# A change to a kernel

A Trainium2 kernel in Tile for eight cores. Each change is traced through the code before it is run; then its result is given, and at the end why.

## The inputs

From the reference program:

~~~python
kernel_name = 'mk_conv_seq_d2_conv_nchw128_r2_b4e403'
~~~

The reference program's inputs, by name, type and shape, before any split over the cores:

~~~text
x: bfloat16 [16, 64, 64, 64]
L0_conv_w1: bfloat16 [64, 64, 3, 3]
L0_conv_b1: bfloat16 [64]
L0_conv_w2: bfloat16 [64, 64, 3, 3]
L0_conv_b2: bfloat16 [64]
L1_conv_qkv_w: bfloat16 [192, 64]
L1_conv_o1_w: bfloat16 [64, 64]
L1_conv_o2_w: bfloat16 [64, 64]
L1_conv_kln_w: bfloat16 [8, 1, 8]
L1_conv_kln_b: bfloat16 [8, 1, 8]
L1_conv_vln_w: bfloat16 [8, 1, 8]
L1_conv_vln_b: bfloat16 [8, 1, 8]
~~~

## The kernel

This version passes the check below.

~~~python
import numpy as np
from concourse import mybir, bass
from concourse.masks import make_identity
from concourse.libnrt import PhysicalAddress, get_dma_mask_from_physical, logical_to_physical_core_id
ACTF = mybir.ActivationFunctionType
ALU = mybir.AluOpType
AX = mybir.AxisListType
BF = mybir.dt.bfloat16
F32 = mybir.dt.float32
ENG = mybir.EngineType
def input_shard_spec():
    return {"x": (("core_a", "core_b", "hbm"), None, None, None)}
def kernel(tc, ins, outs):
    nc = tc.nc
    out = outs[0]
    x = ins["x"]
    N = 4096
    idx = np.arange(128)
    eye = np.eye(128, dtype=np.float32)
    same = (idx[:, None] // 8 == idx[None, :] // 8).astype(np.float32)
    hm = (idx[:, None] % 64 // 8 == np.arange(8)[None, :]).astype(np.float32)
    gones = (idx[:, None] // 8 == np.arange(16)[None, :]).astype(np.float32)
    half = (idx[:, None] // 64 == idx[None, :] // 64).astype(np.float32)
    mats = nc.inline_tensor(np.concatenate([eye - same / 8.0, gones, half], axis=1).astype(np.float32))
    msk = nc.inline_tensor(np.concatenate([same[:, :64] / N, same[:, :64], hm], axis=1).astype(np.float32))
    with (
        tc.sbuf_pool(name="sb", bufs=1) as sb,
        tc.sbuf_pool(name="wk", bufs=2) as wk,
        tc.psum_pool(name="pp", bufs=1) as pp,
    ):
        zz = sb.tile([128, 512], BF, name="zz")
        nc.vector.memset(zz[:], 0.0)
        xs = [sb.tile([128, 34, 64], BF, name=f"xs{i}") for i in range(2)]
        nc.gpsimd.dma_start(out=xs[0][64:128, 0:18, :], in_=x[0][:, 31:49, :])
        ident = sb.tile([128, 128], BF, name="ident")
        make_identity(nc, ident[:])
        ident = ident[:]
        wn = sb.tile([128, 576], BF, name="wn")
        nc.sync.dma_start(out=wn[0:64, :], in_=ins["L0_conv_w1"].rearrange("o i a b -> o (i a b)"))
        nc.scalar.dma_start(out=wn[64:128, :], in_=ins["L0_conv_w2"].rearrange("o i a b -> o (i a b)"))
        nc.sync.dma_start(out=xs[0][0:64, 1:18, :], in_=x[0][:, 0:17, :])
        nc.sync.dma_start(out=xs[0][0:64, 18:34, :], in_=x[0][:, 17:33, :])
        nc.scalar.dma_start(out=xs[0][64:128, 18:33, :], in_=x[0][:, 49:64, :])
        nc.sync.dma_start(out=xs[1][0:64, 1:34, :], in_=x[1][:, 0:33, :])
        nc.sync.dma_start(out=xs[1][64:128, 0:33, :], in_=x[1][:, 31:64, :])
        warm = sb.tile([128, 1], F32, name="warm")
        nc.scalar.activation(warm[:], zz[:, 0:1], ACTF.Sqrt)
        bias_h = sb.tile([128, 2], BF, name="bias_h")
        for h in range(2):
            for j in range(2):
                nc.gpsimd.dma_start(out=bias_h[64 * h:64 * h + 64, j:j + 1], in_=ins[f"L0_conv_b{j + 1}"].rearrange("(a b) -> a b", b=1))
        mat = sb.tile([128, 272], BF, name="mat")
        nc.gpsimd.dma_start(out=mat[:], in_=mats[:])
        mk = sb.tile([128, 136], F32, name="mk")
        nc.gpsimd.dma_start(out=mk[:], in_=msk[:])
        qkvw = ins["L1_conv_qkv_w"].rearrange("(h t d) i -> t h d i", t=3, d=8)
        wvk = sb.tile([128, 2, 64], BF, name="wvk")
        lm = sb.tile([128, 2, 64], BF, name="lm")
        on2 = sb.tile([64, 2, 64], BF, name="on2")
        nc.gpsimd.dma_start(out=wvk[0:64, 0, :], in_=qkvw[2])
        nc.gpsimd.dma_start(out=wvk[64:128, 0, :], in_=qkvw[1])
        nc.gpsimd.dma_start(out=lm[0:64, 0, :], in_=ins["L1_conv_o1_w"][:, :])
        nc.gpsimd.dma_start(out=lm[64:128, 0, :], in_=qkvw[0])
        nc.gpsimd.dma_start(out=on2[:, 0, :], in_=ins["L1_conv_o2_w"][:, :])
        kb = sb.tile([64, 2, 64], BF, name="kb")
        for j, n in enumerate(("L1_conv_kln_w", "L1_conv_kln_b")):
            src = ins[n].rearrange("h a d -> a (h d)").broadcast_to((64, 64))
            nc.gpsimd.dma_start(out=kb[:, j, :], in_=src)
        colh = sb.tile([128, 2], BF, name="colh")
        for j, s in enumerate(("w", "b")):
            nc.gpsimd.dma_start(out=colh[0:64, j:j + 1], in_=ins[f"L1_conv_vln_{s}"].rearrange("h a d -> (h d) a"))
            nc.gpsimd.dma_start(out=colh[64:128, j:j + 1], in_=ins[f"L1_conv_kln_{s}"].rearrange("h a d -> (h d) a"))
        XT = [sb.tile([128, 34, 66], BF, name=f"XT{i}") for i in range(2)]
        T = [sb.tile([128, 66, 34], BF, name=f"T{i}") for i in range(2)]
        XF = [sb.tile([128, 32, 64], BF, name=f"XF{i}") for i in range(2)]
        OA = [sb.tile([128, 32, 64], BF, name=f"OA{i}") for i in range(2)]
        stage = [sb.tile([128, 8, 2048], BF, name=f"stage{i}") for i in range(2)]
        for i in range(2):
            nc.vector.memset(xs[i][0:64, 0:1, :], 0.0)
            nc.vector.memset(xs[i][64:128, 33:34, :], 0.0)
            for j in (0, 65):
                nc.vector.memset(XT[i][:, :, j:j + 1], 0.0)
                nc.vector.memset(T[i][:, j:j + 1, :], 0.0)
            nc.vector.memset(T[i][0:64, :, 0:1], 0.0)
            nc.vector.memset(T[i][64:128, :, 33:34], 0.0)
        MT = [sb.tile([128, 128], BF, name=f"MT{i}") for i in range(2)]
        o2bd = sb.tile([128, 128], BF, name="o2bd")
        nc.gpsimd.memset(o2bd[:], 0.0)
        rh = [sb.tile([128, 64], BF, name=f"rh{i}") for i in range(2)]
        centre_t = mat[:, 0:128]
        gones_t = mat[:, 128:144]
        half_t = mat[:, 144:272]
        W1 = sb.tile([128, 9, 64], BF, name="W1")
        W2 = sb.tile([128, 9, 64], BF, name="W2")
        bias = sb.tile([128, 2], F32, name="bias")
        nc.vector.tensor_copy(bias[:, 0:1], bias_h[:, 0:1])
        nc.vector.tensor_scalar(bias[:, 1:2], bias_h[:, 1:2], 1.0 / 3.0, None, op0=ALU.mult)
        def one(tag, shape, dt=F32):
            return pp.tile([128, *shape], dt, name=f"p{tag}", tag=f"p{tag}")
        def pair(n, shape):
            return [one(f"{n}{h}", shape) for h in "ab"]
        def small(n, shape, dt=F32):
            return one(f"s{n}", shape, dt)
        def spin(t, n):
            for _ in range(n):
                nc.tensor.matmul(t[:], zz[:, 0:128], zz[:], start=True, stop=True)
        def weights():
            pz = one("2a", [512])
            spin(pz, 6)
            for n, a, b in ((0, 0, 5), (1, 5, 9)):
                pw = small(n, [8, 128], BF)
                for t in range(a, b):
                    for c in range(2):
                        nc.tensor.transpose(pw[64 * c:64 * c + 64, t - a, :], wn[:, t:t + 568:9], ident)
                nc.scalar.copy(W1[:, a:b, :], pw[:, 0:b - a, 0:64])
                nc.vector.tensor_scalar(W2[:, a:b, :], pw[:, 0:b - a, 64:128], 1.0 / 3.0, None, op0=ALU.mult)
            nc.vector.tensor_copy(XT[1][:, :, 1:65], xs[1][:])
            for t in (wvk, lm, on2):
                nc.gpsimd.tensor_copy(t[:, 1, :], t[:, 0, :])
        nc.vector.tensor_copy(XT[0][:, 0:18, 1:65], xs[0][:, 0:18, :])
        nc.vector.tensor_copy(XT[0][:, 18:34, 1:65], xs[0][:, 18:34, :])
        b1 = bias[:, 0:1]
        b2 = bias[:, 1:2]
        TAPS = (3, 4, 5, 6, 7, 8, 0, 1, 2)
        def conv1(i, row, rows, n, mid=None):
            ps = pair(n, [16, 32])
            for k, t in enumerate(TAPS):
                if mid and k == 6:
                    mid()
                dy, dx = divmod(t, 3)
                for r in range(2):
                    for c in range(2):
                        nc.tensor.matmul(
                            ps[r][64 * c:64 * c + 64, 0:rows, :],
                            W1[64 * r:64 * r + 64, t, :],
                            XT[i][64 * r:64 * r + 64, row + dy:row + dy + rows, 32 * c + dx:32 * c + dx + 32],
                            start=(k == 0), stop=(k == 8),
                        )
            return lambda: conv1_out(i, row, rows, ps)
        def conv1_out(i, row, rows, ps):
            for r in range(2):
                lo = 32 * r + row + 1
                for o, s, cs, ci, co in (
                    (0, 0, 128, slice(0, 32), slice(1, 33)),
                    (0, 64, 64, slice(0, 1), slice(33, 34)),
                    (64, 0, 64, slice(31, 32), slice(0, 1)),
                ):
                    dst = T[i][o:o + cs, lo:lo + rows, co]
                    src = ps[r][s:s + cs, 0:rows, ci]
                    if r == 0:
                        nc.scalar.activation(dst, src, ACTF.Relu, bias=b1[s:s + cs], scale=1.0)
                    else:
                        nc.vector.tensor_scalar(dst, src, b1[s:s + cs], 0.0, op0=ALU.add, op1=ALU.max)
        def conv2_mm(i, n, row, rows, res, mid=None):
            ps = [one(t, [16, 32]) for t in n] if isinstance(n, tuple) else pair(n, [16, 32])
            if res:
                for r in range(2):
                    for c in range(2):
                        nc.tensor.matmul(ps[r][64 * c:64 * c + 64, 0:rows, :], ident[:, 64 * c:64 * c + 64], XT[i][:, row + 1:row + 1 + rows, 32 * r + 1:32 * r + 33], start=True, stop=False)
            for k, t in enumerate(TAPS):
                dy, dx = divmod(t, 3)
                if mid and k in mid:
                    mid[k]()
                for r in range(2):
                    for c in range(2):
                        lo = 32 * c + row + dy
                        nc.tensor.matmul(
                            ps[r][64 * c:64 * c + 64, 0:rows, :],
                            W2[64 * r:64 * r + 64, t, :],
                            T[i][64 * r:64 * r + 64, lo:lo + rows, dx:dx + 32],
                            start=(k == 0 and not res), stop=(k == 8),
                        )
            return ps
        def conv2(i, row, rows, n):
            conv2_out(i, row, rows, conv2_mm(i, n, row, rows, False))
        def conv2_out(i, row, rows, ps, res=False):
            lo = row + 1
            for r in range(2):
                xv = XT[i][:, lo:lo + rows, 32 * r + 1:32 * r + 33]
                if res:
                    nc.scalar.activation(xv, ps[r][:, 0:rows, :], ACTF.Identity, bias=b2, scale=1.0)
                    continue
                nc.vector.scalar_tensor_tensor(out=xv, in0=ps[r][:, 0:rows, :], scalar=b2, in1=xv, op0=ALU.add, op1=ALU.add)
            if row == 0:
                nc.vector.tensor_copy(XT[i][0:64, 33, 1:65], XT[i][64:128, 1, 1:65])
            if row + rows == 32:
                nc.vector.tensor_copy(XT[i][64:128, 0, 1:65], XT[i][0:64, 32, 1:65])
        def conv_last(i, n, row, rows, res=False):
            conv_last_out(i, row, rows, conv2_mm(i, n, row, rows, res), res)
        def conv_last_out(i, row, rows, ps, res=False):
            late = []
            for r in range(2):
                dst = XF[i][:, row:row + rows, 32 * r:32 * r + 32]
                src = ps[r][:, 0:rows, :]
                if not res:
                    xv = XT[i][:, row + 1:row + 1 + rows, 32 * r + 1:32 * r + 33]
                    nc.vector.scalar_tensor_tensor(out=xv, in0=src, scalar=b2, in1=xv, op0=ALU.add, op1=ALU.add)
                    late.append((dst, xv))
                elif r == 0 or res == 2:
                    nc.scalar.activation(dst, src, ACTF.Relu, bias=b2, scale=1.0)
                else:
                    nc.vector.tensor_scalar(dst, src, b2, 0.0, op0=ALU.add, op1=ALU.max)
            for dst, xv in late:
                nc.vector.tensor_scalar(dst, xv, 0.0, None, op0=ALU.max)
        def piece(i, conv, row, rows, n):
            if conv == 5:
                conv_last(i, n, row, rows)
            elif conv % 2 == 0:
                conv1(i, row, rows, n)()
            else:
                conv2(i, row, rows, n)
        def conv_round(i, rnd, n):
            conv, k = divmod(rnd, 2)
            piece(i, conv, 16 * k, 16, n)
        WVK = sb.tile([128, 128], BF, name="WVK")
        O1T = sb.tile([128, 64], BF, name="O1T")
        WQT = sb.tile([128, 64], BF, name="WQT")
        QB = sb.tile([128, 64], BF, name="QB")
        KD = sb.tile([128, 64], BF, name="KD")
        GT = sb.tile([128, 64], BF, name="GT")
        XQ = sb.tile([128, 2048], BF, name="XQ")
        Q = sb.tile([128, 64], F32, name="Q")
        WW = sb.tile([64, 64], F32, name="WW")
        BK = sb.tile([64, 64], BF, name="BK")
        rhc = sb.tile([128, 64], BF, name="rhc")
        col = sb.tile([128, 3], F32, name="col")
        bvm = sb.tile([64, 64], BF, name="bvm")
        def l1_setup(part):
            if part == 0:
                p = small(0, [128])
                nc.tensor.matmul(p[:], wvk[:].rearrange("p a b -> p (a b)"), centre_t, start=True, stop=True)
                nc.scalar.copy(WVK[:], p[:])
                p = small(1, [64])
                nc.tensor.matmul(p[:], on2[:].rearrange("p a b -> p (a b)"), ident[0:64, 0:64], start=True, stop=True)
                nc.scalar.copy(o2bd[0:64, 0:64], p[0:64, :])
                nc.scalar.copy(o2bd[64:128, 64:128], p[64:128, :])
            elif part == 1:
                p = small(0, [64])
                lmf = lm[:].rearrange("p a b -> p (a b)")
                nc.tensor.matmul(p[:], lmf[0:64], ident[0:64, 0:64], start=True, stop=True)
                nc.scalar.copy(O1T[:], p[:])
                nc.gpsimd.tensor_copy(QB[0:64, :], O1T[0:64, :])
                p = small(1, [64])
                nc.tensor.matmul(p[:], lmf[64:128], ident[64:128, 64:128], start=True, stop=True)
                nc.scalar.copy(WQT[:], p[:])
                nc.gpsimd.tensor_copy(col[:, 0:2], colh[:])
                nc.gpsimd.tensor_scalar(col[:, 2:3], col[:, 0:1], 1.0 / N, None, op0=ALU.mult)
                for j, dst in ((0, WW), (1, BK)):
                    nc.gpsimd.tensor_tensor(dst[:], kb[:, j, :], mk[0:64, 0:64], op=ALU.mult)
                    nc.gpsimd.tensor_scalar(dst[:], dst[:], col[0:64, 0:1], None, op0=ALU.mult)
                nc.gpsimd.tensor_scalar(bvm[:], mk[0:64, 64:128], col[0:64, 1:2], None, op0=ALU.mult)
                nc.gpsimd.tensor_copy(rhc[0:64, :], ident[0:64, 0:64])
            else:
                p = small(1, [64])
                nc.tensor.matmul(p[64:128, :], bvm[:], O1T[0:64, :], start=True, stop=True)
                nc.scalar.copy(Q[64:128, :], p[64:128, :])
                nc.gpsimd.tensor_copy(QB[64:128, :], Q[64:128, :])
                nc.gpsimd.tensor_scalar(KD[64:128, :], ident[64:128, 64:128], col[64:128, 1:2], None, op0=ALU.mult)
                nc.gpsimd.tensor_scalar(rhc[64:128, :], Q[64:128, :], col[64:128, 1:2], None, op0=ALU.mult)
        S, SQ, PK, SD, RR = {}, {}, {}, {}, {}
        def xchunk(i, q):
            return XF[i][:, 8 * q:8 * q + 8, :].rearrange("p a b -> p (a b)")
        def kv_cm(i, q, n, defer=False):
            xf = xchunk(i, q)
            cm = [one(t, [512]) for t in n] if isinstance(n, tuple) else pair(n, [512])
            for h in range(2):
                for c in range(2):
                    nc.tensor.matmul(cm[h][64 * c:64 * c + 64], WVK[64 * h:64 * h + 64, 64 * c:64 * c + 64], xf[64 * h:64 * h + 64, :], start=True, stop=True)
            sq = [wk.tile([128, 512], BF, name="sq", tag="sq", bufs=6) for _ in range(2)]
            SQ[i, q] = sq
            def square(h):
                nc.scalar.activation(sq[h][:], cm[h][:], ACTF.Square)
            if defer:
                return square
            square(0)
            square(1)
        def kv_pk(i, q, n, dve=(0, 0)):
            xf = xchunk(i, q)
            pk = [one(t, [4, 128]) for t in n] if isinstance(n, tuple) else pair(n, [4, 128])
            for s in range(4):
                for h in range(2):
                    for c in range(2):
                        m = 2 * s + c
                        nc.tensor.matmul(pk[h][64 * c:64 * c + 64, s, :], xf[64 * h:64 * h + 64, 64 * m:64 * m + 64], WVK[64 * h:64 * h + 64, :], start=True, stop=True)
            st = S[i, q]
            PK[i, q] = pk
            for h in range(2):
                if dve is None:
                    continue
                if dve[h]:
                    nc.vector.tensor_copy(st[:, 4 * h:4 * h + 4, 0:64], pk[h][:, :, 0:64])
                else:
                    nc.scalar.copy(st[:, 4 * h:4 * h + 4, 0:64], pk[h][:, :, 0:64])
        def kv_tok(i, q, n, dve=False):
            xf = xchunk(i, q)
            pk = [one(t, [4, 128]) for t in n] if isinstance(n, tuple) else pair(n, [4, 128])
            for s in range(4):
                for h in range(2):
                    for c in range(2):
                        m = 2 * s + c
                        nc.tensor.matmul(pk[h][64 * c:64 * c + 64, s, :], xf[64 * h:64 * h + 64, 64 * m:64 * m + 64], WVK[64 * h:64 * h + 64, :], start=True, stop=True)
            st = wk.tile([128, 8, 144], BF, name="st", tag="st", bufs=4)
            S[i, q] = st
            sqt = wk.tile([128, 128, 8], BF, name="sqt", tag="sqt", bufs=2)
            PK[i, q] = pk
            dst = [sqt[:, 64 * h:64 * h + 64, :].rearrange("p a d -> p (a d)") for h in range(2)]
            def by_dve():
                kv = [st[:, 4 * h:4 * h + 4, 0:128] for h in range(2)]
                for h in range(2):
                    nc.vector.tensor_copy(kv[h], pk[h][:])
                for h in range(2):
                    nc.vector.tensor_tensor(dst[h].rearrange("p (a b) -> p a b", a=4), kv[h], kv[h], op=ALU.mult)
                return lambda: tok_tree(i, q, sqt)
            if dve:
                return by_dve
            for h in range(2):
                nc.scalar.activation(dst[h], pk[h][:].rearrange("p a b -> p (a b)"), ACTF.Square)
            tok_tree(i, q, sqt)
        def tok_tree(i, q, sqt):
            a1 = wk.tile([128, 128, 4], F32, name="a1", tag="a1", bufs=2)
            nc.gpsimd.tensor_tensor(a1[:], sqt[:, :, 0:4], sqt[:, :, 4:8], op=ALU.add)
            a2 = wk.tile([128, 128, 2], F32, name="a2", tag="a2", bufs=2)
            nc.gpsimd.tensor_tensor(a2[:], a1[:, :, 0:2], a1[:, :, 2:4], op=ALU.add)
            ssq = wk.tile([128, 8, 16], F32, name="ssq", tag="ssq", bufs=2)
            nc.gpsimd.tensor_tensor(ssq[:].rearrange("p a (b o) -> p (a b) o", o=1), a2[:, :, 0:1], a2[:, :, 1:2], op=ALU.add)
            SQ[i, q] = ssq
        def tok_copy(i, q, dve=False):
            for h in range(2):
                cp = nc.vector.tensor_copy if dve and h else nc.scalar.copy
                cp(S[i, q][:, 4 * h:4 * h + 4, 0:128], PK[i, q][h][:])
        def tok_norm(i, q, defer=False, eng=None):
            return kv_norm(i, q, S[i, q], SQ[i, q][:], eng, defer)
        def kv_ss(i, q, n, eng=None, defer=False):
            eng = eng or nc.vector
            ssp = one(n, [8, 16])
            for h in range(2):
                for s in range(4):
                    nc.tensor.matmul(ssp[:, 4 * h + s, :], SQ[i, q][h][:, 128 * s:128 * s + 128], gones_t, start=True, stop=True)
            st = wk.tile([128, 8, 144], BF, name="st", tag="st", bufs=4)
            S[i, q] = st
            return kv_norm(i, q, st, ssp[:], eng, defer)
        def v_copy(i, q):
            for h in range(2):
                v_half(i, q, h, 64)
        def v_half(i, q, h, n):
            nc.scalar.copy(S[i, q][:, 4 * h:4 * h + 4, 0:n], PK[i, q][h][:, :, 0:n])
        def kv_norm(i, q, st, ss, eng=None, defer=False):
            eng = eng or nc.vector
            sd = wk.tile([128, 8, 16], F32, name="sd", tag="sd", bufs=4)
            SD[i] = sd
            nc.scalar.activation(sd[:], ss, ACTF.Sqrt, scale=1.0 / 7.0)
            sde = wk.tile([128, 8, 16], F32, name="sde", tag="sde", bufs=4)
            pr = wk.tile([128, 8, 8], F32, name="pr", tag="pr", bufs=4)
            rr = wk.tile([128, 8, 8], F32, name="rr", tag="rr", bufs=4)
            def scales(part=2):
                if part != 1:
                    eng.tensor_scalar(sde[:], sd[:], 1e-5, None, op0=ALU.add)
                if part == 0:
                    return
                eng.tensor_tensor(pr[:], sde[:, :, 0:8], sde[:, :, 8:16], op=ALU.mult)
            def recip():
                nc.vector.reciprocal(rr[:], pr[:])
            def cols(act=False):
                if act:
                    nc.scalar.copy(st[:, :, 136:144], sde[:, :, 0:8])
                else:
                    nc.gpsimd.tensor_copy(st[:, :, 136:144], sde[:, :, 0:8])
                nc.gpsimd.tensor_tensor(st[:, :, 128:136], rr[:], sde[:, :, 8:16], op=ALU.mult)
            RR[i, q] = rr
            if defer:
                return recip, cols, scales
            scales()
            recip()
            cols()
        def kv_k(i, q, pool=None):
            st, pk, rr = S[i, q], PK.get((i, q)), RR[i, q]
            if pool:
                kk = st[:, :, 64:128].rearrange("p g (h d) -> p g h d", d=8)
                pool.tensor_tensor(kk, kk, rr[:].rearrange("p g (h o) -> p g h o", o=1).broadcast_to((128, 8, 8, 8)), op=ALU.mult)
                return
            for h in range(2):
                k_half(i, q, h)
        def k_half(i, q, h, pool=False):
            st, rr = S[i, q], RR[i, q]
            g = slice(4 * h, 4 * h + 4)
            dst = st[:, g, 64:128]
            src = dst if pool else PK[i, q][h][:, :, 64:128]
            (nc.gpsimd if pool else nc.vector).tensor_tensor(
                dst.rearrange("p g (h d) -> p g h d", d=8),
                src.rearrange("p g (h d) -> p g h d", d=8),
                rr[:, g, :].rearrange("p g (h o) -> p g h o", o=1).broadcast_to((128, 4, 8, 8)),
                op=ALU.mult,
            )
        R = {}
        def r_chunk(i, q):
            if q == 0:
                R[i] = one("1b" if i else "s1", [80])
            for g in range(8):
                st = S[i, q]
                nc.tensor.matmul(R[i][:], st[:, g, 0:128], st[:, g, 64:144], start=(q == 0 and g == 0), stop=(q == 3 and g == 7))
        MM = {}
        def mix_a(i, last):
            Rt = R[i]
            t1 = wk.tile([64, 64], BF, name="t1", tag="t1")
            sv = wk.tile([128, 1], F32, name="sv", tag="sv")
            j8 = wk.tile([128, 8], F32, name="j8", tag="j8")
            o1s = wk.tile([64, 64], BF, name="o1s", tag="o1s")
            if last is not None:
                nc.scalar.activation(warm[:], last, ACTF.Gelu)
            nc.vector.scalar_tensor_tensor(out=j8[0:64], in0=Rt[0:64, 64:72], scalar=1.0, in1=mk[0:64, 128:136], op0=ALU.mult, op1=ALU.mult, accum_out=sv[0:64, 0:1])
            nc.vector.scalar_tensor_tensor(out=j8[64:128], in0=Rt[64:128, 72:80], scalar=col[64:128, 2:3], in1=mk[64:128, 128:136], op0=ALU.mult, op1=ALU.mult, accum_out=sv[64:128, 0:1])
            nc.vector.tensor_tensor(t1[:], Rt[0:64, 0:64], WW[:], op=ALU.mult)
            nc.vector.tensor_scalar(o1s[:], O1T[0:64, :], sv[0:64, 0:1], None, op0=ALU.mult)
            MM[i] = t1, o1s, sv
        def mix_g(i):
            t1, o1s, sv = MM[i]
            G = small(0, [64])
            nc.tensor.matmul(G[64:128, :], t1[:], O1T[0:64, :], start=True, stop=False)
            nc.tensor.matmul(G[64:128, :], BK[:], o1s[:], start=False, stop=True)
            nc.vector.scalar_tensor_tensor(out=rh[i][64:128, :], in0=Q[64:128, :], scalar=sv[64:128, 0:1], in1=G[64:128, :], op0=ALU.mult, op1=ALU.add)
        def mix_b(i):
            Mp = small(1, [2, 64])
            lmf = lm[:].rearrange("p a b -> p (a b)")
            nc.tensor.matmul(Mp[:], lmf, rhc[:].rearrange("p (o c) -> p o c", o=1).broadcast_to((128, 2, 64)), start=True, stop=False)
            nc.tensor.matmul(Mp[:], lmf[64:128], rh[i][64:128].rearrange("p (o c) -> p o c", o=1).broadcast_to((64, 2, 64)), start=False, stop=True)
            nc.vector.tensor_tensor(MT[i][:], Mp[:].rearrange("p a b -> p (a b)"), half_t, op=ALU.mult)
        def mix_q():
            Rt = R[1]
            t1 = wk.tile([64, 64], F32, name="tq", tag="tq")
            td = wk.tile([128, 64], BF, name="td", tag="td")
            sv = wk.tile([128, 1], F32, name="sv", tag="sv")
            j8 = wk.tile([128, 8], F32, name="j8", tag="j8")
            nc.vector.scalar_tensor_tensor(out=j8[0:64], in0=Rt[0:64, 64:72], scalar=1.0, in1=mk[0:64, 128:136], op0=ALU.mult, op1=ALU.mult, accum_out=sv[0:64, 0:1])
            nc.vector.scalar_tensor_tensor(out=j8[64:128], in0=Rt[64:128, 72:80], scalar=col[64:128, 2:3], in1=mk[64:128, 128:136], op0=ALU.mult, op1=ALU.mult, accum_out=sv[64:128, 0:1])
            nc.vector.tensor_tensor(t1[:], Rt[0:64, 0:64], WW[:], op=ALU.mult)
            nc.vector.scalar_tensor_tensor(out=td[64:128], in0=ident[64:128, 64:128], scalar=sv[64:128, 0:1], in1=KD[64:128], op0=ALU.mult, op1=ALU.add)
            nc.vector.scalar_tensor_tensor(out=td[0:64], in0=BK[:], scalar=sv[0:64, 0:1], in1=t1[:], op0=ALU.mult, op1=ALU.add)
            return td
        def mix_r(td):
            G = small(0, [64])
            for h in (0, 64):
                nc.tensor.matmul(G[h:h + 64, :], td[:], QB[:], start=True, stop=True)
            nc.vector.tensor_copy(GT[:], G[:])
        XP = {}
        def xq(q, tag, copy=True):
            p = one(tag, [512])
            x = xchunk(1, q)
            for h in (0, 64):
                nc.tensor.matmul(p[h:h + 64], WQT[h:h + 64, :], x[h:h + 64, :], start=True, stop=True)
            XP[q] = p
            if copy:
                xq_copy(q)
            return p
        def xq_copy(q):
            nc.scalar.copy(XQ[:, 512 * q:512 * q + 512], XP[q][:])
        UP = {}
        def u_o(lo, n, tag):
            p = one(tag, [512])[:, 0:n]
            x = XF[1][:].rearrange("p a b -> p (a b)")[:, lo:lo + n]
            for h in (0, 64):
                nc.tensor.matmul(p[h:h + 64], O1T[h:h + 64, :], x[h:h + 64, :], start=True, stop=False)
            UP[lo] = p
        def u_q(lo, n, tag):
            if lo not in UP:
                u_o(lo, n, tag)
            p = UP[lo]
            for h in (0, 64):
                nc.tensor.matmul(p[h:h + 64], GT[h:h + 64, :], XQ[h:h + 64, lo:lo + n], start=False, stop=True)
            g1 = wk.tile([128, 512], BF, name="g1", tag="g1", bufs=4)
            nc.scalar.activation(g1[:, 0:n], p, ACTF.Gelu)
            G1[1, lo] = g1
        G1 = {}
        def u_a(i, lo, n, tag):
            p = one(tag, [512])[:, 0:n]
            x = XF[i][:].rearrange("p a b -> p (a b)")[:, lo:lo + n]
            nc.tensor.matmul(p, MT[i][:], x, start=True, stop=True)
            g1 = wk.tile([128, 512], BF, name="g1", tag="g1", bufs=4)
            nc.scalar.activation(g1[:, 0:n], p, ACTF.Gelu)
            G1[i, lo] = g1
        def u_b(i, lo, n, tag, dve=False):
            p = one(tag, [512])[:, 0:n]
            x = XF[i][:].rearrange("p a b -> p (a b)")[:, lo:lo + n]
            oa = OA[i][:].rearrange("p a b -> p (a b)")[:, lo:lo + n]
            g1 = G1[i, lo][:, 0:n]
            if not dve:
                nc.tensor.matmul(p, ident, x, start=True, stop=False)
            nc.tensor.matmul(p, o2bd[:], g1, start=dve, stop=True)
            if dve:
                u2 = wk.tile([128, 512], F32, name="u2", tag="u2", bufs=2)
                nc.vector.tensor_tensor(u2[:], p, x, op=ALU.add)
                p = u2[:]
            nc.scalar.activation(oa, p, ACTF.Gelu)
        def ship(cc, i, pc, lo, n):
            oa = OA[i][:].rearrange("p a b -> p (a b)")[:, lo:lo + n]
            order = (1, 4, 2, 5, 6, 3, 7)
            for arm in tc.SwitchCoreId([ENG.Pool, ENG.SP], n=128):
                rank = arm.logical % 8
                root_l = arm.logical - rank
                def phys(r):
                    return logical_to_physical_core_id(root_l + r, arm.pa.node_id, trn_type="TRN2")
                root = phys(0)
                rpa = PhysicalAddress.from_phys(root, node_id=arm.pa.node_id)
                base = 7 * (2 * i + pc)
                if rank == 0:
                    cc.wait_entry_barrier(synchronizes=[stage[i][:, 0, lo:lo + n]])
                    def put(eng, img, src):
                        d = out[img].rearrange("c (a h) w -> a c (h w)", a=2)
                        eng.dma_start(out=d[:, :, lo:lo + n], in_=src)
                    put(nc.sync, i, oa)
                    for m, r in enumerate(order):
                        cnt = bin(get_dma_mask_from_physical(phys(r), root)).count("1")
                        cc.wait_inc(cc.sems[base + r - 1], cnt, acquire=[stage[i][:, r, lo:lo + n]])
                        put(nc.gpsimd if n <= 512 and m % 2 == 0 else nc.sync, 2 * r + i, stage[i][:, r, lo:lo + n])
                else:
                    mask = get_dma_mask_from_physical(arm.pa.phys, root)
                    cc.remote_dma(stage[i][:, rank, lo:lo + n], oa, remote_sem=cc.sems[base + rank - 1],
                                  pid=rpa.pnc, routing_id=rpa.rid, dma_engine_mask=mask)
        with tc.collective(replica_groups=[list(range(8))], shared_outs=[stage[0][:], stage[1][:]], sems=35) as cc:
            with tc.manual_schedule(engines={ENG.PE}):
                weights()
                fill = ((0, 0, 8), (0, 8, 12), (0, 20, 12), (1, 0, 12), (1, 12, 8), (1, 20, 12))
                n = 0
                for g in range(5):
                    conv_round(0, 2 * g, n % 3)
                    conv_round(0, 2 * g + 1, (n + 1) % 3)
                    piece(1, *fill[g], (n + 2) % 3)
                    n += 3
                    if g in (2, 3, 4):
                        l1_setup(g - 2)
                conv_round(0, 10, 0)
                piece(1, *fill[5], 1)
            with tc.manual_schedule(engines={ENG.PE, ENG.Activation, ENG.DVE, ENG.Pool}):
                psl = conv2_mm(0, 0, 16, 16, False, {2: lambda: kv_tok(0, 0, 2), 4: lambda: kv_tok(0, 1, ("s0", "s1"))})
                tok_copy(0, 0)
                tok_copy(0, 1)
                conv_last_out(0, 16, 16, psl)
                tok_norm(0, 0)
                conv_round(1, 4, 1)
                kv_k(0, 0, nc.vector)
                kv_tok(0, 2, 2)
                tok_copy(0, 2, True)
                ev = conv1(1, 16, 16, 0)
                ev()
                tok_norm(0, 1)
                kv_k(0, 1, nc.vector)
                kv_tok(0, 3, ("s0", "1a"))
                r_chunk(0, 0)
                tok_norm(0, 2)
                tok_copy(0, 3)
                kv_k(0, 2, nc.vector)
                ps6 = conv2_mm(1, 2, 0, 16, True)
                conv2_out(1, 0, 16, ps6, True)
                n3 = tok_norm(0, 3, True)
                ps7 = conv2_mm(1, 0, 16, 16, False)
                r_chunk(0, 1)
                r_chunk(0, 2)
                conv2_out(1, 16, 16, ps7)
                n3[2]()
                n3[0]()
                n3[1]()
                kv_k(0, 3, nc.vector)
                ev = conv1(1, 0, 16, 1)
                r_chunk(0, 3)
                ev()
                mix_a(0, SD[0][:, 0, 0:1])
                ev = conv1(1, 16, 16, 2, lambda: mix_g(0))
                mix_b(0)
                ev()
                psl = conv2_mm(1, 1, 0, 8, False)
                u_a(0, 0, 512, "0a")
                u_a(0, 512, 512, "0b")
                u_a(0, 1024, 512, "s0")
                u_a(0, 1536, 512, "s1")
                conv_last_out(1, 0, 8, psl)
                u_b(0, 0, 512, "2a", True)
                tok0 = kv_tok(1, 0, 1, True)
                u_b(0, 512, 512, "2b", True)
                tree0 = tok0()
                ship(cc, 0, 0, 0, 1024)
                tree0()
                u_b(0, 1024, 512, "s0")
                u_b(0, 1536, 512, "s1")
                ship(cc, 0, 1, 1024, 1024)
                conv_last(1, 0, 8, 8)
                nc.scalar.activation(warm[:], OA[0][:, 31, 63:64], ACTF.Sqrt, scale=0.0)
                conv_last(1, 2, 16, 8)
                N = []
                def cm1():
                    kv_cm(1, 1, 0)
                    N.append(tok_norm(1, 0, True))
                def cm2():
                    N.append(kv_cm(1, 2, 2, True))
                    N[1](0)
                psl = conv2_mm(1, ("s0", "s1"), 24, 8, True, {0: cm1, 6: cm2})
                conv_last_out(1, 24, 8, psl, 1)
                N[0][2]()
                n1 = kv_ss(1, 1, "1a", None, True)
                kv_pk(1, 1, 0, None)
                n1[2](0)
                N[1](1)
                sq3 = kv_cm(1, 3, ("s0", "s1"), True)
                sq3(0)
                N[0][0]()
                n1[2](1)
                n1[0]()
                kv_k(1, 0, nc.gpsimd)
                N[0][1]()
                spin(one("1b", [512]), 1)
                n2 = kv_ss(1, 2, "1a", None, True)
                n2[2](0)
                sq3(1)
                kv_pk(1, 2, 2, None)
                k_half(1, 1, 0)
                n1[1]()
                v_half(1, 1, 1, 128)
                n2[2](1)
                n2[0]()
                k_half(1, 1, 1, True)
                n3 = kv_ss(1, 3, "1a", None, True)
                kv_pk(1, 3, ("s0", "s1"), None)
                xq(1, "0b", False)
                r_chunk(1, 0)
                n3[2]()
                v_copy(1, 2)
                k_half(1, 2, 0)
                n3[0]()
                k_half(1, 2, 1)
                v_half(1, 1, 0, 64)
                xq(0, "0a", False)
                n2[1](True)
                v_copy(1, 3)
                n3[1](True)
                kv_k(1, 3)
                r_chunk(1, 1)
                r_chunk(1, 2)
                xq_copy(1)
                xq_copy(0)
                nc.scalar.activation(warm[:], S[1, 3][:, 7, 63:64], ACTF.Gelu)
                r_chunk(1, 3)
                td = mix_q()
                u_o(0, 256, "1a")
                u_o(256, 256, "s1")
                xq(2, "2a")
                q3 = xq(3, "2b", False)
                mix_r(td)
                nc.vector.tensor_copy(XQ[:, 1536:2048], q3[:])
                u_o(512, 512, "0a")
                u_q(0, 256, "1a")
                u_q(256, 256, "s1")
                u_b(1, 0, 256, "0b")
                u_b(1, 256, 256, "s0")
                u_o(1024, 512, "2a")
                ship(cc, 1, 0, 0, 512)
                u_q(512, 512, "0a")
                u_q(1024, 512, "2a")
                u_b(1, 512, 512, "1a")
                ship(cc, 1, 1, 512, 512)
                u_q(1536, 512, "s1")
                u_b(1, 1024, 512, "2b")
                u_b(1, 1536, 512, "0b")
                ship(cc, 1, 2, 1024, 1024)
~~~

## The check

Each version is built for the chip and then run in the instruction-level simulator with its race detector on. The run must end, and the outputs must be finite and agree with the reference within bounds. A version can fail by a data race, a semaphore race, a deadlock, NaN or inf, wrong values, a read of memory that it has not written, or a refusal by the build. The simulator fills memory that was never written with NaN and refuses most reads of bytes that still belong to an earlier tile. Tile gives a tile its slot at its first write; tiles of one tag take their slots in the order in which the code first writes them, while other ready work may be reordered; a deadlock over slots is found when the kernel is built.

## Change 1, to the kernel above

~~~diff
--- before.py
+++ after.py
@@ -306,10 +306,10 @@
             dst = [sqt[:, 64 * h:64 * h + 64, :].rearrange("p a d -> p (a d)") for h in range(2)]
             def by_dve():
                 kv = [st[:, 4 * h:4 * h + 4, 0:128] for h in range(2)]
-                for h in range(2):
-                    nc.vector.tensor_copy(kv[h], pk[h][:])
-                for h in range(2):
-                    nc.vector.tensor_tensor(dst[h].rearrange("p (a b) -> p a b", a=4), kv[h], kv[h], op=ALU.mult)
+                nc.scalar.activation(dst[0], pk[0][:].rearrange("p a b -> p (a b)"), ACTF.Square)
+                nc.vector.tensor_copy(kv[1], pk[1][:])
+                nc.vector.tensor_tensor(dst[1].rearrange("p (a b) -> p a b", a=4), kv[1], kv[1], op=ALU.mult)
+                nc.vector.tensor_copy(kv[0], pk[0][:])
                 return lambda: tok_tree(i, q, sqt)
             if dve:
                 return by_dve
@@ -426,20 +426,26 @@
             nc.vector.tensor_tensor(MT[i][:], Mp[:].rearrange("p a b -> p (a b)"), half_t, op=ALU.mult)
         def mix_q():
             Rt = R[1]
-            t1 = wk.tile([64, 64], F32, name="tq", tag="tq")
+            t1 = wk.tile([64, 64], BF, name="tq", tag="tq")
             td = wk.tile([128, 64], BF, name="td", tag="td")
             sv = wk.tile([128, 1], F32, name="sv", tag="sv")
             j8 = wk.tile([128, 8], F32, name="j8", tag="j8")
             nc.vector.scalar_tensor_tensor(out=j8[0:64], in0=Rt[0:64, 64:72], scalar=1.0, in1=mk[0:64, 128:136], op0=ALU.mult, op1=ALU.mult, accum_out=sv[0:64, 0:1])
             nc.vector.scalar_tensor_tensor(out=j8[64:128], in0=Rt[64:128, 72:80], scalar=col[64:128, 2:3], in1=mk[64:128, 128:136], op0=ALU.mult, op1=ALU.mult, accum_out=sv[64:128, 0:1])
             nc.vector.tensor_tensor(t1[:], Rt[0:64, 0:64], WW[:], op=ALU.mult)
-            nc.vector.scalar_tensor_tensor(out=td[64:128], in0=ident[64:128, 64:128], scalar=sv[64:128, 0:1], in1=KD[64:128], op0=ALU.mult, op1=ALU.add)
-            nc.vector.scalar_tensor_tensor(out=td[0:64], in0=BK[:], scalar=sv[0:64, 0:1], in1=t1[:], op0=ALU.mult, op1=ALU.add)
-            return td
-        def mix_r(td):
-            G = small(0, [64])
+            nc.vector.tensor_scalar(td[64:128], ident[64:128, 64:128], sv[64:128, 0:1], None, op0=ALU.mult)
+            nc.vector.tensor_scalar(td[0:64], BK[:], sv[0:64, 0:1], None, op0=ALU.mult)
+            return t1, td
+        def mix_k():
+            MM["G"] = G = small(0, [64])
             for h in (0, 64):
-                nc.tensor.matmul(G[h:h + 64, :], td[:], QB[:], start=True, stop=True)
+                nc.tensor.matmul(G[h:h + 64, :], KD[64:128, :], QB[64:128, :], start=True, stop=False)
+        def mix_r(t1, td):
+            G = MM["G"]
+            for h in (0, 64):
+                nc.tensor.matmul(G[h:h + 64, :], t1[:], QB[0:64, :], start=False, stop=False)
+            for h in (0, 64):
+                nc.tensor.matmul(G[h:h + 64, :], td[:], QB[:], start=False, stop=True)
             nc.vector.tensor_copy(GT[:], G[:])
         XP = {}
         def xq(q, tag, copy=True):
@@ -586,21 +592,23 @@
                 conv_last(1, 2, 16, 8)
                 N = []
                 def cm1():
-                    kv_cm(1, 1, 0)
+                    sq1 = kv_cm(1, 1, 0, True)
+                    sq1(0)
                     N.append(tok_norm(1, 0, True))
+                    sq1(1)
                 def cm2():
                     N.append(kv_cm(1, 2, 2, True))
                     N[1](0)
                 psl = conv2_mm(1, ("s0", "s1"), 24, 8, True, {0: cm1, 6: cm2})
+                N[0][2]()
                 conv_last_out(1, 24, 8, psl, 1)
-                N[0][2]()
+                N[0][0]()
                 n1 = kv_ss(1, 1, "1a", None, True)
                 kv_pk(1, 1, 0, None)
                 n1[2](0)
                 N[1](1)
                 sq3 = kv_cm(1, 3, ("s0", "s1"), True)
                 sq3(0)
-                N[0][0]()
                 n1[2](1)
                 n1[0]()
                 kv_k(1, 0, nc.gpsimd)
@@ -632,21 +640,23 @@
                 n3[1](True)
                 kv_k(1, 3)
                 r_chunk(1, 1)
+                xq(2, "2a", False)
                 r_chunk(1, 2)
                 xq_copy(1)
                 xq_copy(0)
                 nc.scalar.activation(warm[:], S[1, 3][:, 7, 63:64], ACTF.Gelu)
+                xq_copy(2)
                 r_chunk(1, 3)
-                td = mix_q()
+                t1, td = mix_q()
+                mix_k()
                 u_o(0, 256, "1a")
                 u_o(256, 256, "s1")
-                xq(2, "2a")
+                mix_r(t1, td)
                 q3 = xq(3, "2b", False)
-                mix_r(td)
                 nc.vector.tensor_copy(XQ[:, 1536:2048], q3[:])
-                u_o(512, 512, "0a")
                 u_q(0, 256, "1a")
                 u_q(256, 256, "s1")
+                u_o(512, 512, "0a")
                 u_b(1, 0, 256, "0b")
                 u_b(1, 256, 256, "s0")
                 u_o(1024, 512, "2a")
~~~

### Trace

1. The hunks, in order.
 - `by_dve`: half 0 is squared by ACT from `pk[0]`, while DVE copies and squares half 1 and then copies half 0. It touches banks 1a/1b, `st` and `sqt`.
 - `mix_q`: `t1` becomes BF, `td` is two `tensor_scalar` results, and two tiles are returned.
 - `mix_k` (new) and `mix_r`: G in tag `ps0` is summed from KD, `t1` and `td`.
 - `cm1`: `square` for (1,1) is deferred around `tok_norm(1, 0, True)`.
 - `N[0][2]()` moves before `conv_last_out`, and `N[0][0]()` moves right after it.
 - The tail: `xq(2, "2a", False)` moves before `r_chunk(1, 2)`, its copy goes before `r_chunk(1, 3)`, `mix_r` goes before `xq(3)`, and `u_o(512)` goes after the first two `u_q`.

2. `by_dve`. `pk` for (1,0) has n=1, so it is banks 1a and 1b, each [4,128] fp32, 2 KiB. ACT now reads 1a for `dst[0]`, which is `sqt[:, 0:64, :]` flattened to 512; the source `pk[0]` flattened is also 512. DVE writes `kv[1]` (st groups 4..7, columns 0:128), then `dst[1]` as [128,4,128], then `kv[0]`. Every byte of `sqt` and of `st[..., 0:128]` is still written.
 Can ACT and DVE read bank 1a at once? The Trainium skill, on PSUM, states that read against read by two engines in one bank and quadrant also collides. The Square is issued before the DVE copy of `pk[0]` on the same PSUM tile, and Tile serializes a same-bank pair on two engines, so the copy waits for ACT. Closed.

3. Slots for that hunk. `st` has four buffers and (1,0) is the fifth use; (0,0) was last read by `r_chunk(0, 0)`, far earlier. `sqt` has two buffers and this is the fifth; the third, (0,2), was read by Pool's `tok_tree` long before. Square comes after the Gelu of `u_b(0, 512, ...)` on ACT, and that Gelu needs only PE and DVE work written earlier. `tree0()` runs on Pool after both producers of `sqt`. No cycle.

4. `mix_q`. `t1` is [64,64] BF: `Rt[0:64, 0:64]` is the one PSUM input and WW is in SBUF. `td[64:128]` is `ident` times `sv[64:128]`, and `td[0:64]` is BK times `sv[0:64]`. Inputs and scalar start at partition 64 or 0 together, and the scalars are fp32. All 128 partitions of `td` are written. The second use of tag `sv` fits two buffers. Legal.

5. Algebra of G. Before: `td.T @ QB` with lower rows BK·sv + t1 and upper rows I·sv + KD. After: `KD[64:128].T @ QB[64:128]` + `t1.T @ QB[0:64]` + the scaled parts `td.T @ QB`. The four terms are the same. KD[64:128] is written by Pool in `l1_setup(2)`, as are QB[64:128] there and QB[0:64] in part 1; all precede this. KD[0:64] is never written; is it read? The operand is `KD[64:128, :]`, so no. `t1` now rounds to BF, where formerly the sum t1 + BK·sv was rounded to BF in `td`; the error is of the same size. Operands are all BF.

6. Accumulation flags. KD with h=0 has start=True and clears quadrants 0 and 1 of bank s0; h=64 clears quadrants 2 and 3. Neither clears the other's bits. `t1` and `td` use start=False over the same 64 columns and add. Between `mix_k` and `mix_r` only `u_o` into 1a and s1 run, so no other start hits s0. The stop is on the last matmul of each half, and `GT` is copied after that.

7. Row tiles. KD runs on rows 64..127 and `t1` on rows 0..63, both into bank s0 and the same quadrants. Can they be in flight together? The Trainium skill's PSUM page warns that writes of different row tiles into one bank × quadrant collide if simultaneous, and software must prevent it; Tile gives two TensorE instructions queue order only. By hand the PE order is: KD h=0 (64,0), KD h=64 (64,64), `u_o(0)` at (0,0) and (64,64), `u_o(256)` at (0,0) and (64,64), then `t1` at (0,0) and (0,64). Each `u_o` streams 256 columns, KD only 64. `t1` h=0 shares array tile (0,0) with `u_o(256)` h=0, which is later than both KD matmuls. The skill's TensorE page says matmuls start and end in program order, so when `u_o(256)` h=0 has freed that tile KD has ended. `t1` h=64 follows `t1` h=0. `td` uses all 128 rows and so needs the tiles `t1` occupies; the two `t1` matmuls differ in quadrant. No simultaneous write follows from the order, though a detector that wants a semaphore between row tiles would object; this remains the residual risk.

8. Bank s0 before `mix_k`: its previous tile is `kv_pk(1, 3, ("s0", "s1"))`, read by `v_copy(1, 3)` and `kv_k(1, 3)`, both issued earlier, and `r_chunk(1, 3)` already needs their results. The next s0 tile is `u_b(1, 256, 256, "s0")`, after the `GT` copy. Closed.

9. `cm1`. `kv_cm(1, 1, 0, True)` returns `square`; `N[0]` is still the `tok_norm` tuple since it is the first append, and `N[1]` the closure from `cm2`. The `sq` first writes are (1,1)0, (1,1)1, (1,2)0, (1,2)1, (1,3)0, (1,3)1: six in six buffers. `sq1(1)` waits behind a Sqrt that needs Pool's `tree0()`, issued before. `kv_ss(1, 1)` follows both squares.

10. `N[0][2]()` writes `sde` and `pr`, then `N[0][0]()` writes `rr` from `pr`; both still precede `n1`, so slot order within `sde`, `pr` and `rr` is unchanged. `kv_k(1, 0, nc.gpsimd)` reads `rr` later. `conv_last_out` on DVE is delayed by a Sqrt that needs nothing from it.

11. Tail. `xq(2, "2a", False)` takes 2a after `kv_pk(1, 2, 2, None)`, whose readers `v_copy(1, 2)` and `k_half(1, 2, 0)` are already issued. `xq_copy(2)` fills XQ[1024:1536] before `u_q(1024)`, and frees 2a for `u_o(1024, 512, "2a")`. `q3` in 2b is copied to XQ[1536:2048] before `u_q(1536)`. `u_o(512, 512, "0a")` follows `xq_copy(0)`; `UP[512]` exists before `u_q(512)`. All waits point backwards in program order.

12. Weighing. No certain fault was met. The riskiest new access is `t1` into G after KD from the other row tile; it is closed by the `u_o(256, 256, "s1")` matmuls between them and in-order matmul completion. The forecast is a pass, with a PSUM bank objection as the main alternative.

Verdict before the run: it passes the check (chance of passing: 77 in 100).

### Result

The version failed with a data race.

~~~text
concourse.bass_interp.WorkerRaceCondition: Worker process crashed during simulation: 3 (exit code 1), 5 (exit code 1), 6 (exit code 1), 8 (exit code 1)
Worker 3 raised bass_rust.PsumBankConflict: PSUM bank conflict (core 2): PE WRITE(ps0_2712) and the earlier PE WRITE(ps0_2712) both use PSUM bank 1, partitions 0-31, and nothing orders them: the earlier instruction is PE instruction #2590 and engine PE is only synchronized with PE instructions through #2588. PSUM collision: two Tensor Engine matmuls from different row tiles (stationary operands at SBUF partitions 64 and 0, tiling mode 64x64) write the same PSUM bank quadrant (partitions 0-63 and 0-63) without ordering. The PE array runs different row tiles of one tiling mode concurrently; on t [cut]
Prior Instruction I-2713 :  PE Matmult out=[dt.float32@ps0_2712_set:[[64, 64], [1, 64]]] in=[dt.bfloat16@QB_192_set+4096:[[64, 64], [1, 64]], dt.bfloat16@KD_193_set+4096:[[64, 64], [1, 64]]] start_tensor_calc=True stop_tensor_calc=False tile_size=(64, 64) tile_position=(64, 0) ldweights=False  layer=timed_kernel
Current Instruction I-2721 :  PE Matmult out=[dt.float32@ps0_2712_set:[[64, 64], [1, 64]]] in=[dt.bfloat16@QB_192_set:[[64, 64], [1, 64]], dt.bfloat16@tq_2703_set:[[64, 64], [1, 64]]] start_tensor_calc=False stop_tensor_calc=False tile_size=(64, 64) tile_position=(0, 0) ldweights=False  layer=timed_kernel
Prior Instruction Traceback:
File "kernel.py", line 651, in kernel
mix_k()
File "kernel.py", line 442, in mix_k
nc.tensor.matmul(G[h:h + 64, :], KD[64:128, :], QB[64:128, :], start=True, stop=False)
~~~

## Trying a fix

Step 7 names this pair but closes it on order alone. I-2713 (#2590) is `mix_k`'s first KD matmul, row tile (64, 0); I-2721 is `mix_r`'s first `t1` matmul, (0, 0), known only through #2588. A 128-row KD matmul, with `KD[0:64]` zeroed, removes the separate row tile.

~~~diff
--- before.py
+++ after.py
@@ -218,4 +218,5 @@
         QB = sb.tile([128, 64], BF, name="QB")
         KD = sb.tile([128, 64], BF, name="KD")
+        nc.gpsimd.memset(KD[0:64, :], 0.0)
         GT = sb.tile([128, 64], BF, name="GT")
         XQ = sb.tile([128, 2048], BF, name="XQ")
@@ -440,5 +441,5 @@
             MM["G"] = G = small(0, [64])
             for h in (0, 64):
-                nc.tensor.matmul(G[h:h + 64, :], KD[64:128, :], QB[64:128, :], start=True, stop=False)
+                nc.tensor.matmul(G[h:h + 64, :], KD[:], QB[:], start=True, stop=False)
         def mix_r(t1, td):
             G = MM["G"]
~~~

KD now occupies all rows, then `t1` uses rows 0 to 63; `mix_b` already goes from 128 rows to 64 in one bank. The zero rows add nothing, QB is fully written, and no space is added. The main new doubt is the move from `t1` to the 128-row `td`, which the first message may have hidden. Both start at partition 0 in different tiling modes, so a pass is likely. Chance of passing: 85 in 100.

The patched version passed the check.

The pass confirms that `KD[:]` with `QB[:]`, beside zeroed `KD[0:64, :]`, ends the conflict, and that the check accepts the 64-row `t1` matmuls between 128-row ones; the patched version was not run on a chip. It cures the fault and gives up no part of the change: `mix_k` still runs before `mix_r`, now also behind a Pool memset.

## Why change 1 failed

The Trainium skill's PSUM page and the message give the rule: software must order writes of different row tiles of one tiling mode into one bank quadrant. Before the change, each half of G was one 128-row `td` matmul. The change made the first half a KD matmul at (64, 0) and then a `t1` matmul at (0, 0), both in tiling mode 64x64 and into partitions 0 to 63 of one bank, with no wait that covers the first.

On a chip a real overlap raises a collision or gives wrong sums. Whether the `u_o` matmuls between keep the two apart is not run.

The trace in hindsight. Step 7 went wrong. It named the right pair and the right rule, then wrote "No simultaneous write follows from the order" and left the detector's objection as "residual risk". It took in-order matmul completion, plus `u_o(256)` occupying tile (0,0), as an ordering. That is a timing argument, and the PSUM page leaves ordering between row tiles to software.

The argument was also thinner for the other half: `t1` with h=64 runs at (0,64), a tile that neither `u_o` uses, and step 7 rested it only on following h=0.

Step 12 then called this access "closed". The slices `KD[64:128, :]` and `t1[:]` with one G, and the lack of any PE wait on a consumer of KD's result, showed the fault before the run. The slot, algebra and flag counts of steps 3, 5, 6 and 9 hold on recount. Step 10's "both still precede `n1`" is inexact for `N[0][0]()`, which before the change came after `n1 = kv_ss(...)`; the slot order it concludes still holds, since `N[0][0]()` preceded `n1[0]()` in both versions. The pass of the patched version shows no second fault.

To carry over. When two matmuls of one tiling mode read from different row tiles and write one PSUM bank quadrant, whether they accumulate or not, look for a semaphore wait that covers the earlier matmul or an explicit drain between them; intervening matmuls and queue order do not count as either.
